# A change to a kernel

A Trainium2 kernel in Tile for eight cores. Each change is traced through the code before it is run; then its result is given, and at the end why.

## The inputs

From the reference program:

~~~python
kernel_name = 'mk_adj_preln_d2_adj_r2_2b9f6e'
~~~

The reference program's inputs, by name, type and shape, before any split over the cores:

~~~text
x: bfloat16 [3327, 256]
adj: bfloat16 [3327, 3327]
L0_gnn_W_sa: bfloat16 [256, 256]
L0_gnn_a_sa: bfloat16 [1, 512]
L0_gnn_W_gcnb: bfloat16 [256, 256]
L0_gnn_b_gcnb: bfloat16 [256]
L0_gnn_Wa: bfloat16 [1, 512]
L0_gnn_ba: bfloat16 [1]
L0_gnn_Wb: bfloat16 [1, 512]
L0_gnn_bb: bfloat16 [1]
L1_gnn_W: bfloat16 [256, 256]
L1_gnn_b: bfloat16 [256]
~~~

## The kernel

This version passes the check below.

~~~python
from concourse import mybir
import concourse.bass as bass
from concourse.masks import make_identity
BF = mybir.dt.bfloat16
F32 = mybir.dt.float32
U16 = mybir.dt.uint16
ALU = mybir.AluOpType
ACT = mybir.ActivationFunctionType
N = 3327
D = 256
R = 416
HX = 262
CH = [(0, 128), (128, 128), (256, 128), (384, 32)]
H1 = 256
W2 = R - H1
EPS = 1e-5
BIG = 32768.0
def input_shard_spec():
    return {}
def kernel(tc, ins, outs):
    with tc.sbuf_pool(name="sb", bufs=1) as sb, tc.psum_pool(name="ps", bufs=1) as ps, tc.manual_schedule():
        def group(name, w):
            return [sb.tile([128, 8, w], BF, name=f"{name}{c}", tag=f"{name}{c}") for c in range(3)] + [
                sb.tile([128, 2, w], BF, name=f"{name}3", tag=f"{name}3")]
        hg, h2g, og = group("hg", HX), group("h2g", D), group("og", D)
        with tc.collective(replica_groups=[list(range(8))], shared_outs=[t[:] for t in hg + h2g + og], sems=12) as cc:
            body(tc, ins, outs, sb, ps, cc, hg, h2g, og)
        out = outs[0]
        sp, act = tc.nc.sync, tc.nc.scalar
        for c in range(3):
            sp.dma_start(out=out[0:7 * R, :].rearrange("(r l) f -> l r f", l=R)[c * 128:(c + 1) * 128],
                         in_=og[c][:, 0:7, :])
            act.dma_start(out=out[2911 + c * 128:2911 + (c + 1) * 128, :], in_=og[c][:, 7, :])
        for r in range(8):
            o = r * R + 384 - (r == 7)
            act.dma_start(out=out[o:o + 32, :].rearrange("(t p) f -> p t f", t=2),
                          in_=og[3][r * 16:(r + 1) * 16, :, :])
def body(tc, ins, outs, sb, ps, cc, hg, h2g, og):
    nc = tc.nc
    x, adj = ins["x"], ins["adj"]
    pe, dve, act, pool, sp = nc.tensor, nc.vector, nc.scalar, nc.gpsimd, nc.sync
    def S(shape, dt, name, tag=None):
        return sb.tile(shape, dt, name=name, tag=tag or name)
    def P(shape, dt, tag, bufs=1):
        return ps.tile(shape, dt, name=f"p_{tag}", tag=tag, bufs=bufs)
    def TR(shape, dt=F32):
        return P(shape, dt, "tr", 3)
    pid = sp.partition_id()
    base = nc.s_assert_within(sp.snap(pid * R - (pid + 1) // 8), 0, N - R,
                               skip_runtime_bounds_check_because="pid is in range(8)")
    rows = S([12, 128], BF, "rows")
    act.dma_start(out=rows[0:4, :], in_=ins["L0_gnn_a_sa"][0, :].rearrange("(q p) -> q p", p=128))
    wsa = S([128, 2, D], BF, "wsa")
    act.dma_start(out=wsa[:], in_=ins["L0_gnn_W_sa"].rearrange("(k p) o -> p k o", p=128))
    act.dma_start(out=rows[4:8, :], in_=ins["L0_gnn_Wa"][0, :].rearrange("(q p) -> q p", p=128))
    act.dma_start(out=rows[8:12, :], in_=ins["L0_gnn_Wb"][0, :].rearrange("(q p) -> q p", p=128))
    dum = S([1, 1], F32, "dum")
    dve.memset(dum[:], 0.0)
    act.activation(dum[:], dum[:], ACT.Exp)
    xo = S([128, 4, D], BF, "xo")
    sp.dma_start(out=xo[:, 0:3, :], in_=x[bass.ds(base, 384), :].rearrange("(c p) f -> p c f", p=128))
    sp.dma_start(out=xo[:32, 3, :], in_=x[bass.ds(base + 384, 32), :])
    A = [S([104, 4, 832], BF, f"A{b}") for b in range(4)]
    for b in range(4):
        segs = [(0, 832 * b, 832)] if b < 3 else [(0, 2496, 416), (417, 2912, 415)]
        for o, s, n in segs:
            sp.dma_start(out=A[b][:, :, o:o + n],
                         in_=adj[bass.ds(base, R), s:s + n].rearrange("(c p) f -> p c f", p=104))
    wb = S([128, 2, 258], BF, "wb")
    sp.dma_start(out=wb[:, :, 0:D], in_=ins["L0_gnn_W_gcnb"].rearrange("(k p) o -> p k o", p=128))
    brow = S([1, 258], BF, "brow")
    sp.dma_start(out=brow[:, 0:D], in_=ins["L0_gnn_b_gcnb"][:].rearrange("(a f) -> a f", a=1))
    sp.dma_start(out=brow[:, D:D + 1], in_=ins["L0_gnn_ba"][:].rearrange("(a f) -> a f", a=1))
    sp.dma_start(out=brow[:, D + 1:D + 2], in_=ins["L0_gnn_bb"][:].rearrange("(a f) -> a f", a=1))
    w1 = S([128, 2, D], BF, "w1")
    sp.dma_start(out=w1[:], in_=ins["L1_gnn_W"].rearrange("(k p) o -> p k o", p=128))
    b1bc = S([128, D], BF, "b1bc")
    sp.dma_start(out=b1bc[:], in_=ins["L1_gnn_b"][:].partition_broadcast(128))
    ident = S([128, 128], BF, "ident")
    make_identity(nc, ident[:])
    identf = S([128, 128], F32, "identf")
    make_identity(nc, identf[:])
    ones = S([128, 1], BF, "ones")
    pool.memset(ones[:], 1.0)
    onesf = S([128, 1], F32, "onesf")
    pool.memset(onesf[:], 1.0)
    one_row = S([1, 128], BF, "one_row")
    pool.memset(one_row[:], 1.0)
    zrow = S([1, 512], BF, "zrow")
    pool.memset(zrow[:], 0.0)
    mhalf = S([128, 1], F32, "mhalf")
    pool.memset(mhalf[:], -0.5)
    hx = S([128, 4, HX], BF, "hx")
    pool.memset(hx[:, :, D:D + 2], 1.0)
    pool.memset(A[3][:, :, R:R + 1], 0.0)
    def zero_bank(t):
        pe.matmul(t, zrow[:, 0:128], zrow[:], start=True, stop=False, skip_group_check=True)
    rt = TR([128, 12], BF)
    pe.transpose(rt[:], rows[:], ident[:12, :12])
    rc = S([128, 12], BF, "rc")
    dve.tensor_copy(rc[:], rt[:])
    wT = S([128, 2, D], BF, "wT")
    wtp = TR([128, 2, D], BF)
    for oc in range(2):
        for k in range(2):
            pe.transpose(wtp[:, oc, k * 128:(k + 1) * 128], wsa[:, k, oc * 128:(oc + 1) * 128], ident[:])
    dve.tensor_copy(wT[:], wtp[:])
    abc = S([128, 4, 128], BF, "abc")
    dve.tensor_copy(abc[:], rc[:, 0:4].unsqueeze(2).to_broadcast([128, 4, 128]))
    vps = TR([128, 2, D])
    for s in range(2):
        for oc in range(2):
            pe.matmul(vps[:, s, :], abc[:, 2 * s + oc, :], wT[:, oc, :], start=(oc == 0), stop=(oc == 1))
    vbc = S([128, 2, D], F32, "vbc")
    act.copy(vbc[:], vps[:])
    dve.tensor_copy(wb[:, :, D], rc[:, 4:6])
    dve.tensor_copy(wb[:, :, D + 1], rc[:, 8:10])
    wg = S([128, 2, 2], BF, "wg")
    dve.tensor_copy(wg[:, :, 0], rc[:, 6:8])
    dve.tensor_copy(wg[:, :, 1], rc[:, 10:12])
    xn = S([128, 4, D], F32, "xn")
    scr = S([128, D], F32, "scr")
    st = S([128, 4, 6], F32, "st")
    mv = S([128, 4, 2], F32, "mv")
    rstd = S([128, 4], F32, "rstd")
    nmr = S([128, 4], F32, "nmr")
    sl = S([128, 4], F32, "sl")
    sr = S([128, 4], F32, "sr")
    ve = S([128, 4], F32, "ve")
    def norm_stats(c):
        n = CH[c][1]
        dve.bn_stats(st[:n, c, :], xo[:n, c, :])
        dve.bn_aggr(mv[:n, c, :], st[:n, c, :])
        dve.tensor_scalar(ve[:n, c:c + 1], mv[:n, c, 1:2], EPS, None, op0=ALU.add)
        pool.tensor_tensor(rstd[:n, c:c + 1], ve[:n, c:c + 1], mhalf[:n, :], op=ALU.pow)
    def norm_apply(c):
        n = CH[c][1]
        cs = slice(c, c + 1)
        dve.scalar_tensor_tensor(nmr[:n, cs], mv[:n, c, 0:1], -1.0, rstd[:n, cs], op0=ALU.mult, op1=ALU.mult)
        act.activation(hx[:n, c, 0:D], xo[:n, c, :], ACT.Relu, bias=nmr[:n, cs], scale=rstd[:n, cs])
        dve.tensor_scalar(xn[:n, c, :], xo[:n, c, :], rstd[:n, cs], nmr[:n, cs], op0=ALU.mult, op1=ALU.add)
        dve.scalar_tensor_tensor(scr[:n, :], xn[:n, c, :], 0.0, vbc[:n, 1, :], op0=ALU.max, op1=ALU.mult,
                                 accum_out=sr[:n, cs])
        dve.tensor_scalar(hx[:n, c, D + 2:D + 4].bitcast(F32), sr[:n, cs], -0.99, None, op0=ALU.mult)
        act.activation(hx[:n, c, D + 4:D + 6].bitcast(F32), sr[:n, cs], ACT.Exp, scale=-0.01)
    norm_stats(0)
    norm_stats(1)
    norm_apply(0)
    norm_stats(2)
    norm_apply(1)
    norm_stats(3)
    norm_apply(2)
    norm_apply(3)
    def bcast(cc, dst, src, c, sem):
        if c < 3:
            inc = cc.remote_dma_broadcast_einops(dst[c][:].bitcast(U16), src[:, c, :].bitcast(U16), remote_sem=sem,
                                                 repeat="R p f -> S p R f")
        else:
            inc = cc.remote_dma_broadcast_einops(dst[3][:].bitcast(U16).rearrange("p t f -> p (t f)"),
                                                 src[:32, 3, :].bitcast(U16),
                                                 remote_sem=sem, repeat="R (t p) f -> S (R p) (t f)",
                                                 sizes=dict(t=2))
        cc.wait_inc(sem, inc, acquire=[dst[c][:]])
    sems = cc.sems
    for c in range(4):
        bcast(cc, hg, hx, c, sems[c])
    prs = {}
    for b in range(4):
        for c in range(3):
            prs[(b, c)] = [(2 * b, c), (2 * b + 1, c)]
    prs[(None, 3)] = [(0, 3), (1, 3)]
    Ar = S([104, 4, 2, 8, 16], BF, "Ar")
    def gather_rem(b):
        src = A[b][:].rearrange("i c (r l) -> i c r l", l=R)
        for t in range(2):
            lo = 384 + 16 * t
            pool.tensor_copy(Ar[:, :, t, 2 * b:2 * b + 2, :], src[:, :, :, lo:lo + 16])
    adjT, mT = {}, {}
    def transp(key, eng):
        b, _ = key
        tp = TR([128, 2, 512], BF)
        for k, (r, c) in enumerate(prs[key]):
            for ci in range(4):
                if c < 3:
                    off = (r % 2) * R + c * 128
                    src = A[b][:, ci, off:off + 128]
                else:
                    src = Ar[:, ci, r, :, :].rearrange("i r l -> i (r l)")
                pe.transpose(tp[:, k, ci * 104:(ci + 1) * 104], src, ident[:104, :104])
        at = S([128, 2, R], BF, f"adjT{b}_{c}")
        if eng is act:
            act.copy(at[:], tp[:, :, 0:R])
        else:
            dve.tensor_copy(at[:], tp[:, :, 0:R])
        mt = S([128, 2, R], BF, f"mT{b}_{c}")
        dve.tensor_scalar(mt[:], at[:], 0.0, -BIG, op0=ALU.is_equal, op1=ALU.mult)
        adjT[key], mT[key] = at, mt
    cu = S([128, 4], F32, "cu")
    sln = S([128, R], F32, "sln")
    def left_scores():
        for c, (o, n) in enumerate(CH):
            dve.scalar_tensor_tensor(scr[:n, :], xn[:n, c, :], 0.0, vbc[:n, 0, :], op0=ALU.max, op1=ALU.mult,
                                     accum_out=sl[:n, c:c + 1])
        slp = TR([128, R])
        slb = S([128, 4, 128], F32, "slb")
        for c, (o, n) in enumerate(CH):
            dve.tensor_copy(slb[:n, c, :], sl[:n, c:c + 1].to_broadcast([n, 128]))
            pe.matmul(slp[:, o:o + n], slb[:n, c, :], identf[:n, :n], start=True, stop=True)
        act.mul(sln[:], slp[:], -0.99)
        for c, (o, n) in enumerate(CH):
            act.activation(cu[:n, c:c + 1], sl[:n, c:c + 1], ACT.Exp, scale=0.01)
    hT = S([128, 2, R], BF, "hT")
    def own_hT():
        tp = TR([128, 2, 512], BF)
        for d in range(2):
            for c, (o, n) in enumerate(CH):
                pe.transpose(tp[:, d, o:o + n], hx[:n, c, d * 128:(d + 1) * 128], ident[:n, :n])
        act.copy(hT[:], tp[:, :, 0:R])
    bank = {}
    for t in ("A1", "A2", "E2"):
        bank[t] = P([128, 512], F32, t)
        zero_bank(bank[t][:])
    for i in range(3):
        transp((0, i), act)
    left_scores()
    own_hT()
    engs = [act, dve, act, dve, act, act, dve, act, dve]
    i = 0
    for b in range(1, 4):
        for c in range(3):
            transp((b, c), engs[i])
            i += 1
    for b in range(4):
        gather_rem(b)
    transp((None, 3), act)
    seq = [(b, c) for c in range(3) for b in range(4)] + [(None, 3)]
    hv = [S([128, 8, 258], BF, f"hv{c}", f"A{c}") for c in range(3)] + [S([128, 2, 258], BF, "hv3")]
    A1 = bank["A1"][:].rearrange("p (d n) -> p d n", d=2)
    A2 = bank["A2"][:, 0:2 * W2].rearrange("p (d n) -> p d n", d=2)
    E1 = [P([128, 512], F32, f"E1{c}") for c in range(2)]
    E2 = bank["E2"][:, 0:2 * W2].rearrange("p (d n) -> p d n", d=2)
    T2 = bank["E2"][:, 2 * W2:3 * W2]
    e1, e2 = {}, {}
    def weights(s, lo, n, store):
        key = seq[s]
        w = sb.tile([128, 2, n], F32, name="w", tag=f"w{lo}", bufs=3)
        for k, (r, c) in enumerate(prs[key]):
            dve.scalar_tensor_tensor(w[:, k, :], sln[:, lo:lo + n], hg[c][:, r, D + 2:D + 4].bitcast(F32),
                                     mT[key][:, k, lo:lo + n], op0=ALU.add, op1=ALU.min)
        e = sb.tile([128, 2, n], BF, name="e", tag=f"e{lo}", bufs=6 if lo == 0 else 11)
        act.activation(e[:], w[:], ACT.Exp)
        store[s] = e
    def values(s):
        for r, c in prs[seq[s]]:
            pool.tensor_scalar(hv[c][:, r, :], hg[c][:, r, 0:258], hg[c][:, r, D + 4:D + 6].bitcast(F32), 1.0,
                               op0=ALU.mult, op1=ALU.mult)
    def agg_a(s, dst, lo, n):
        key = seq[s]
        for k, (r, c) in enumerate(prs[key]):
            for d in range(2):
                pe.matmul(dst[:, d, :], hg[c][:, r, d * 128:(d + 1) * 128], adjT[key][:, k, lo:lo + n],
                          start=False, stop=False, skip_group_check=True)
    def agg_e1(s):
        for k, (r, c) in enumerate(prs[seq[s]]):
            for i in range(2):
                pe.matmul(E1[i][:, 0:258], e1[s][:, k, i * 128:(i + 1) * 128], hv[c][:, r, :],
                          start=(s == 0 and k == 0), stop=(s == 12 and k == 1))
    def agg_e2(s):
        for k, (r, c) in enumerate(prs[seq[s]]):
            for d in range(2):
                pe.matmul(E2[:, d, :], hv[c][:, r, d * 128:(d + 1) * 128], e2[s][:, k, :],
                          start=False, stop=False, skip_group_check=True)
    def sum_e2(ss):
        g = 0
        for s in ss:
            for k, (r, c) in enumerate(prs[seq[s]]):
                pe.matmul(T2[32 * g:32 * g + 1, :], hv[c][:, r, D:D + 1], e2[s][:, k, :],
                          start=False, stop=False, skip_group_check=True, tile_position=(0, 32 * g))
                g += 1
    AT = S([128, 2, R], BF, "AT")
    x05 = S([128, 4, D], F32, "x05")
    t1 = S([128, 4, D], F32, "t1")
    g = S([128, 4, 2], F32, "g")
    ET = S([128, 2, R], BF, "ET")
    x1 = S([128, 4, D], F32, "x1")
    y = S([128, 4, D], F32, "y")
    h2 = S([128, 4, D], BF, "h2")
    st2 = S([128, 4, 6], F32, "st2")
    mv2 = S([128, 4, 2], F32, "mv2")
    ve2 = S([128, 4], F32, "ve2")
    rs2 = S([128, 4], F32, "rs2")
    nm2 = S([128, 4], F32, "nm2")
    ca = S([128, 4], F32, "ca")
    def gcn_branch(c):
        o, n = CH[c]
        xb = TR([128, 258])
        for d in range(2):
            pe.matmul(xb[:n, :], AT[:, d, o:o + n], wb[:, d, :], start=(d == 0), stop=False, skip_group_check=True)
        pe.matmul(xb[:n, :], one_row[:, :n], brow[:], start=False, stop=False, skip_group_check=True)
        for d in range(2):
            pe.matmul(xb[:n, D:D + 2], hT[:, d, o:o + n], wg[:, d, :], start=False, stop=(d == 1),
                      skip_group_check=True)
        act.activation(g[:n, c, :], xb[:n, D:D + 2], ACT.Tanh, scale=0.5)
        dve.tensor_scalar(g[:n, c, :], g[:n, c, :], 0.5, 0.5, op0=ALU.mult, op1=ALU.add)
        dve.tensor_scalar(t1[:n, c, :], xb[:n, 0:D], g[:n, c, 1:2], None, op0=ALU.mult)
    def gate(c, total):
        n = CH[c][1]
        cs = slice(c, c + 1)
        dve.scalar_tensor_tensor(ca[:n, cs], cu[:n, cs], EPS, total, op0=ALU.mult, op1=ALU.add)
        dve.reciprocal(ca[:n, cs], ca[:n, cs])
        dve.tensor_tensor(ca[:n, cs], g[:n, c, 0:1], ca[:n, cs], op=ALU.mult)
    def attn_branch(c):
        o, n = CH[c]
        cs = slice(c, c + 1)
        xa = TR([128, D])
        for d in range(2):
            pe.matmul(xa[:n, :], ET[:, d, o:o + n], wsa[:, d, :], start=(d == 0), stop=(d == 1))
        dve.scalar_tensor_tensor(y[:n, c, :], xa[:n, :], ca[:n, cs], t1[:n, c, :], op0=ALU.mult, op1=ALU.add)
        act.activation(y[:n, c, :], y[:n, c, :], ACT.Tanh, scale=0.5)
    def norm2(c):
        n = CH[c][1]
        cs = slice(c, c + 1)
        dve.scalar_tensor_tensor(x1[:n, c, :], y[:n, c, :], 0.5, x05[:n, c, :], op0=ALU.mult, op1=ALU.add)
        dve.bn_stats(st2[:n, c, :], x1[:n, c, :])
        dve.bn_aggr(mv2[:n, c, :], st2[:n, c, :])
        dve.tensor_scalar(ve2[:n, cs], mv2[:n, c, 1:2], EPS, None, op0=ALU.add)
        pool.tensor_tensor(rs2[:n, cs], ve2[:n, cs], mhalf[:n, :], op=ALU.pow)
    def norm2_apply(c):
        n = CH[c][1]
        cs = slice(c, c + 1)
        dve.scalar_tensor_tensor(nm2[:n, cs], mv2[:n, c, 0:1], -1.0, rs2[:n, cs], op0=ALU.mult, op1=ALU.mult)
        act.activation(h2[:n, c, :], x1[:n, c, :], ACT.Relu, bias=nm2[:n, cs], scale=rs2[:n, cs])
        bcast(cc, h2g, h2, c, sems[4 + c])
    LAG = 3
    n2 = 0
    for s in range(13 + LAG):
        if s < 13:
            weights(s, 0, H1, e1)
            values(s)
            agg_a(s, A1, 0, H1)
        if s == 12:
            act.copy(AT[:, :, 0:H1], A1)
        if s >= 4 and n2 < 9:
            weights(n2, H1, W2, e2)
            n2 += 1
        if s >= LAG:
            agg_e1(s - LAG)
    pool.tensor_scalar(x05[:, 0:2, :], xo[:, 0:2, :], 0.5, 1.0, op0=ALU.add, op1=ALU.mult)
    esb = S([128, 2, D], BF, "esb")
    act.copy(esb[:, 0, :], E1[0][:, 0:D])
    dve.tensor_copy(esb[:, 1, :], E1[1][:, 0:D])
    gcn_branch(0)
    gcn_branch(1)
    for c in range(2):
        gate(c, E1[c][:, D:D + 1])
    def a2e2(s):
        if s < 13:
            agg_a(s, A2, H1, W2)
        if s >= LAG:
            agg_e2(s - LAG)
            if (s - LAG) % 2 == 1:
                sum_e2([s - LAG - 1, s - LAG])
            elif s - LAG == 12:
                sum_e2([12])
    for s in range(2):
        a2e2(s)
    for c in range(2):
        tp = TR([128, 2, 128], BF)
        for d in range(2):
            pe.transpose(tp[:, d, :], esb[:, c, d * 128:(d + 1) * 128], ident[:])
        if c == 0:
            act.copy(ET[:, :, 0:128], tp[:])
        else:
            dve.tensor_copy(ET[:, :, 128:256], tp[:])
    for s in range(2, 5):
        a2e2(s)
    attn_branch(0)
    attn_branch(1)
    weights(9, H1, W2, e2)
    norm2(0)
    norm2(1)
    weights(10, H1, W2, e2)
    for s in range(5, 10):
        a2e2(s)
    norm2_apply(0)
    norm2_apply(1)
    pool.tensor_scalar(x05[:, 2:3, :], xo[:, 2:3, :], 0.5, 1.0, op0=ALU.add, op1=ALU.mult)
    pool.tensor_scalar(x05[:32, 3:4, :], xo[:32, 3:4, :], 0.5, 1.0, op0=ALU.add, op1=ALU.mult)
    weights(11, H1, W2, e2)
    weights(12, H1, W2, e2)
    for s in range(10, 13):
        a2e2(s)
    act.copy(AT[:, :, H1:R], A2)
    for s in range(13, 13 + LAG):
        a2e2(s)
    t2s = S([128, W2], F32, "t2s")
    act.copy(ET[:, :, H1:R], E2)
    dve.tensor_copy(t2s[:], T2)
    gcn_branch(2)
    gcn_branch(3)
    for c in (2, 3):
        o, n = CH[c]
        tcol = TR([128, 1])
        pe.matmul(tcol[:n, :], t2s[:, o - H1:o - H1 + n], onesf[:], start=True, stop=True)
        gate(c, tcol[:n, :])
    attn_branch(2)
    attn_branch(3)
    dp = TR([128, 512])
    zero_bank(dp[:])
    for q in range(0, 13, 2):
        gi = 0
        for s in seq[q:q + 2]:
            for k in range(2):
                pe.matmul(dp[32 * gi:32 * gi + 1, 0:R], ones[:], mT[s][:, k, :], start=False, stop=False,
                          skip_group_check=True, tile_position=(0, 32 * gi))
                gi += 1
    norm2(2)
    norm2(3)
    norm2_apply(2)
    norm2_apply(3)
    degr = S([128, R], F32, "degr")
    act.mul(degr[:], dp[:, 0:R], 1.0 / BIG)
    deg = S([128, 4], F32, "deg")
    dinv = S([128, 4], F32, "dinv")
    deg1 = S([128, 4], F32, "deg1")
    dg = S([128, 4, 128], BF, "dg")
    dcol = TR([128, 4])
    for c, (o, n) in enumerate(CH):
        pe.matmul(dcol[:n, c:c + 1], degr[:, o:o + n], onesf[:], start=True, stop=True)
    for c, (o, n) in enumerate(CH):
        cs = slice(c, c + 1)
        dve.tensor_scalar(deg[:n, cs], dcol[:n, cs], 26.0 * 128.0, 1.0, op0=ALU.add, op1=ALU.max)
        dve.reciprocal(dinv[:n, cs], deg[:n, cs])
        dve.tensor_scalar(deg1[:n, cs], deg[:n, cs], 1.0, None, op0=ALU.add)
        pool.tensor_scalar(dg[:n, c, :n], ident[:n, :n], deg1[:n, cs], 1.0, op0=ALU.mult, op1=ALU.mult)
    CT = S([128, 2, R], BF, "CT")
    ob = S([128, 4, D], BF, "ob")
    z = S([128, 4, D], F32, "z", "xn")
    HALF = [(0, H1), (H1, R)]
    C = [[P([128, 512], F32, t) for t in tt] for tt in (("A1", "E10"), ("E11", "A2"))]
    def agg2(hf, s, k, start=False, stop=False):
        lo, hi = HALF[hf]
        r, c = prs[seq[s]][k]
        for d in range(2):
            pe.matmul(C[hf][d][:, 0:hi - lo], h2g[c][:, r, d * 128:(d + 1) * 128], adjT[seq[s]][:, k, lo:hi],
                      start=start, stop=stop, skip_group_check=True)
    def own2(hf):
        lo, hi = HALF[hf]
        for c in (2 * hf, 2 * hf + 1):
            o, n = CH[c]
            for d in range(2):
                pe.matmul(C[hf][d][:, o - lo:o - lo + n], h2[:n, c, d * 128:(d + 1) * 128], dg[:n, c, :n],
                          start=False, stop=False, skip_group_check=True)
    for s in range(8):
        for k in range(2):
            for hf in range(2):
                agg2(hf, s, k, start=(s == 0 and k == 0))
    own2(0)
    own2(1)
    for hf, (lo, hi) in enumerate(HALF):
        for s in range(8, 13):
            for k in range(2):
                agg2(hf, s, k, stop=(s == 12))
        act.copy(CT[:, 0, lo:hi], C[hf][0][:, 0:hi - lo])
        dve.tensor_copy(CT[:, 1, lo:hi], C[hf][1][:, 0:hi - lo])
        if hf == 0:
            continue
        for c in range(4):
            o, n = CH[c]
            zp = TR([128, D])
            for d in range(2):
                pe.matmul(zp[:n, :], CT[:, d, o:o + n], w1[:, d, :], start=(d == 0), stop=(d == 1))
            dve.scalar_tensor_tensor(z[:n, c, :], zp[:n, :], dinv[:n, c:c + 1], b1bc[:n, :],
                                     op0=ALU.mult, op1=ALU.add)
            dve.scalar_tensor_tensor(ob[:n, c, :], z[:n, c, :], 0.0, x1[:n, c, :], op0=ALU.max, op1=ALU.add)
            bcast(cc, og, ob, c, sems[8 + c])
~~~

## The check

Each version is built for the chip and then run in the instruction-level simulator with its race detector on. The run must end, and the outputs must be finite and agree with the reference within bounds. A version can fail by a data race, a semaphore race, a deadlock, NaN or inf, wrong values, a read of memory that it has not written, or a refusal by the build. The simulator fills memory that was never written with NaN and refuses most reads of bytes that still belong to an earlier tile. Tile gives a tile its slot at its first write; tiles of one tag take their slots in the order in which the code first writes them, while other ready work may be reordered; a deadlock over slots is found when the kernel is built. The race detector takes semaphore waits and drains, with what follows from them, as order. Queue order serves between TensorE's matmuls and transposes, except in the row-tile case below; on another engine it does not order a compute instruction's write after an earlier compute instruction's read, whatever the distance. It also counts as data races, when nothing orders them, two engines on one PSUM bank and 32-partition quadrant, reads included; two matmuls from different row tiles of one tiling mode into one bank and quadrant; and two Pool instructions in which different Q7 cores both read or both write the same 16 partitions, the cores being counted from each operand's start partition. A wait on an engine's compute instruction covers its earlier compute instructions. Most reads of SBUF or PSUM bytes last written under another tensor's name are refused, padding included.

## Change 1, to the kernel above

~~~diff
--- before.py
+++ after.py
@@ -61,21 +61,27 @@
     sp.dma_start(out=xo[:, 0:3, :], in_=x[bass.ds(base, 384), :].rearrange("(c p) f -> p c f", p=128))
     sp.dma_start(out=xo[:32, 3, :], in_=x[bass.ds(base + 384, 32), :])
     A = [S([104, 4, 832], BF, f"A{b}") for b in range(4)]
-    for b in range(4):
+    pool.memset(A[3][:, :, R:R + 1], 0.0)
+    def load_adj(b):
         segs = [(0, 832 * b, 832)] if b < 3 else [(0, 2496, 416), (417, 2912, 415)]
         for o, s, n in segs:
             sp.dma_start(out=A[b][:, :, o:o + n],
                          in_=adj[bass.ds(base, R), s:s + n].rearrange("(c p) f -> p c f", p=104))
+    load_adj(0)
+    load_adj(1)
     wb = S([128, 2, 258], BF, "wb")
-    sp.dma_start(out=wb[:, :, 0:D], in_=ins["L0_gnn_W_gcnb"].rearrange("(k p) o -> p k o", p=128))
     brow = S([1, 258], BF, "brow")
-    sp.dma_start(out=brow[:, 0:D], in_=ins["L0_gnn_b_gcnb"][:].rearrange("(a f) -> a f", a=1))
-    sp.dma_start(out=brow[:, D:D + 1], in_=ins["L0_gnn_ba"][:].rearrange("(a f) -> a f", a=1))
-    sp.dma_start(out=brow[:, D + 1:D + 2], in_=ins["L0_gnn_bb"][:].rearrange("(a f) -> a f", a=1))
     w1 = S([128, 2, D], BF, "w1")
-    sp.dma_start(out=w1[:], in_=ins["L1_gnn_W"].rearrange("(k p) o -> p k o", p=128))
     b1bc = S([128, D], BF, "b1bc")
-    sp.dma_start(out=b1bc[:], in_=ins["L1_gnn_b"][:].partition_broadcast(128))
+    def late_loads():
+        load_adj(2)
+        load_adj(3)
+        sp.dma_start(out=wb[:, :, 0:D], in_=ins["L0_gnn_W_gcnb"].rearrange("(k p) o -> p k o", p=128))
+        sp.dma_start(out=brow[:, 0:D], in_=ins["L0_gnn_b_gcnb"][:].rearrange("(a f) -> a f", a=1))
+        sp.dma_start(out=brow[:, D:D + 1], in_=ins["L0_gnn_ba"][:].rearrange("(a f) -> a f", a=1))
+        sp.dma_start(out=brow[:, D + 1:D + 2], in_=ins["L0_gnn_bb"][:].rearrange("(a f) -> a f", a=1))
+        sp.dma_start(out=w1[:], in_=ins["L1_gnn_W"].rearrange("(k p) o -> p k o", p=128))
+        sp.dma_start(out=b1bc[:], in_=ins["L1_gnn_b"][:].partition_broadcast(128))
     ident = S([128, 128], BF, "ident")
     make_identity(nc, ident[:])
     identf = S([128, 128], F32, "identf")
@@ -92,7 +98,6 @@
     pool.memset(mhalf[:], -0.5)
     hx = S([128, 4, HX], BF, "hx")
     pool.memset(hx[:, :, D:D + 2], 1.0)
-    pool.memset(A[3][:, :, R:R + 1], 0.0)
     def zero_bank(t):
         pe.matmul(t, zrow[:, 0:128], zrow[:], start=True, stop=False, skip_group_check=True)
     rt = TR([128, 12], BF)
@@ -106,18 +111,13 @@
             pe.transpose(wtp[:, oc, k * 128:(k + 1) * 128], wsa[:, k, oc * 128:(oc + 1) * 128], ident[:])
     dve.tensor_copy(wT[:], wtp[:])
     abc = S([128, 4, 128], BF, "abc")
-    dve.tensor_copy(abc[:], rc[:, 0:4].unsqueeze(2).to_broadcast([128, 4, 128]))
+    act.copy(abc[:], rc[:, 0:4].unsqueeze(2).to_broadcast([128, 4, 128]))
     vps = TR([128, 2, D])
     for s in range(2):
         for oc in range(2):
             pe.matmul(vps[:, s, :], abc[:, 2 * s + oc, :], wT[:, oc, :], start=(oc == 0), stop=(oc == 1))
     vbc = S([128, 2, D], F32, "vbc")
     act.copy(vbc[:], vps[:])
-    dve.tensor_copy(wb[:, :, D], rc[:, 4:6])
-    dve.tensor_copy(wb[:, :, D + 1], rc[:, 8:10])
-    wg = S([128, 2, 2], BF, "wg")
-    dve.tensor_copy(wg[:, :, 0], rc[:, 6:8])
-    dve.tensor_copy(wg[:, :, 1], rc[:, 10:12])
     xn = S([128, 4, D], F32, "xn")
     scr = S([128, D], F32, "scr")
     st = S([128, 4, 6], F32, "st")
@@ -151,6 +151,11 @@
     norm_stats(3)
     norm_apply(2)
     norm_apply(3)
+    dve.tensor_copy(wb[:, :, D], rc[:, 4:6])
+    dve.tensor_copy(wb[:, :, D + 1], rc[:, 8:10])
+    wg = S([128, 2, 2], BF, "wg")
+    dve.tensor_copy(wg[:, :, 0], rc[:, 6:8])
+    dve.tensor_copy(wg[:, :, 1], rc[:, 10:12])
     def bcast(cc, dst, src, c, sem):
         if c < 3:
             inc = cc.remote_dma_broadcast_einops(dst[c][:].bitcast(U16), src[:, c, :].bitcast(U16), remote_sem=sem,
@@ -164,6 +169,9 @@
     sems = cc.sems
     for c in range(4):
         bcast(cc, hg, hx, c, sems[c])
+    after_sends = S([32, 1], F32, "after_sends")
+    sp.dma_start(out=after_sends[:], in_=hx[0:32, 3, D + 4:D + 6].bitcast(F32))
+    late_loads()
     prs = {}
     for b in range(4):
         for c in range(3):
@@ -220,21 +228,19 @@
     for t in ("A1", "A2", "E2"):
         bank[t] = P([128, 512], F32, t)
         zero_bank(bank[t][:])
-    for i in range(3):
-        transp((0, i), act)
+    seq = [(b, c) for b in range(4) for c in range(3)] + [(None, 3)]
+    evac = [act, act, act, dve, act, dve, act, dve, act, dve, act, dve, act]
+    def transp_step(p):
+        if p in (3, 5, 8, 11):
+            gather_rem((3, 5, 8, 11).index(p))
+        transp(seq[p], evac[p])
+    for p in range(3):
+        transp_step(p)
     left_scores()
     own_hT()
-    engs = [act, dve, act, dve, act, act, dve, act, dve]
-    i = 0
-    for b in range(1, 4):
-        for c in range(3):
-            transp((b, c), engs[i])
-            i += 1
-    for b in range(4):
-        gather_rem(b)
-    transp((None, 3), act)
-    seq = [(b, c) for c in range(3) for b in range(4)] + [(None, 3)]
-    hv = [S([128, 8, 258], BF, f"hv{c}", f"A{c}") for c in range(3)] + [S([128, 2, 258], BF, "hv3")]
+    for p in range(3, 6):
+        transp_step(p)
+    hv = [S([128, 8, 258], BF, f"hv{c}", f"A{c}" if c < 2 else None) for c in range(3)] + [S([128, 2, 258], BF, "hv3")]
     A1 = bank["A1"][:].rearrange("p (d n) -> p d n", d=2)
     A2 = bank["A2"][:, 0:2 * W2].rearrange("p (d n) -> p d n", d=2)
     E1 = [P([128, 512], F32, f"E1{c}") for c in range(2)]
@@ -243,11 +249,11 @@
     e1, e2 = {}, {}
     def weights(s, lo, n, store):
         key = seq[s]
-        w = sb.tile([128, 2, n], F32, name="w", tag=f"w{lo}", bufs=3)
+        w = sb.tile([128, 2, n], F32, name="w", tag=f"w{lo}", bufs=2)
         for k, (r, c) in enumerate(prs[key]):
             dve.scalar_tensor_tensor(w[:, k, :], sln[:, lo:lo + n], hg[c][:, r, D + 2:D + 4].bitcast(F32),
                                      mT[key][:, k, lo:lo + n], op0=ALU.add, op1=ALU.min)
-        e = sb.tile([128, 2, n], BF, name="e", tag=f"e{lo}", bufs=6 if lo == 0 else 11)
+        e = sb.tile([128, 2, n], BF, name="e", tag=f"e{lo}", bufs=6 if lo == 0 else 13)
         act.activation(e[:], w[:], ACT.Exp)
         store[s] = e
     def values(s):
@@ -334,13 +340,15 @@
     LAG = 3
     n2 = 0
     for s in range(13 + LAG):
+        if 3 <= s < 10:
+            transp_step(s + 3)
         if s < 13:
             weights(s, 0, H1, e1)
             values(s)
             agg_a(s, A1, 0, H1)
         if s == 12:
             act.copy(AT[:, :, 0:H1], A1)
-        if s >= 4 and n2 < 9:
+        if s >= 2 and n2 < 13:
             weights(n2, H1, W2, e2)
             n2 += 1
         if s >= LAG:
@@ -376,18 +384,14 @@
         a2e2(s)
     attn_branch(0)
     attn_branch(1)
-    weights(9, H1, W2, e2)
     norm2(0)
     norm2(1)
-    weights(10, H1, W2, e2)
     for s in range(5, 10):
         a2e2(s)
     norm2_apply(0)
     norm2_apply(1)
     pool.tensor_scalar(x05[:, 2:3, :], xo[:, 2:3, :], 0.5, 1.0, op0=ALU.add, op1=ALU.mult)
     pool.tensor_scalar(x05[:32, 3:4, :], xo[:32, 3:4, :], 0.5, 1.0, op0=ALU.add, op1=ALU.mult)
-    weights(11, H1, W2, e2)
-    weights(12, H1, W2, e2)
     for s in range(10, 13):
         a2e2(s)
     act.copy(AT[:, :, H1:R], A2)
@@ -438,11 +442,12 @@
     z = S([128, 4, D], F32, "z", "xn")
     HALF = [(0, H1), (H1, R)]
     C = [[P([128, 512], F32, t) for t in tt] for tt in (("A1", "E10"), ("E11", "A2"))]
+    seq2 = [(b, c) for c in range(3) for b in range(4)] + [(None, 3)]
     def agg2(hf, s, k, start=False, stop=False):
         lo, hi = HALF[hf]
-        r, c = prs[seq[s]][k]
-        for d in range(2):
-            pe.matmul(C[hf][d][:, 0:hi - lo], h2g[c][:, r, d * 128:(d + 1) * 128], adjT[seq[s]][:, k, lo:hi],
+        r, c = prs[seq2[s]][k]
+        for d in range(2):
+            pe.matmul(C[hf][d][:, 0:hi - lo], h2g[c][:, r, d * 128:(d + 1) * 128], adjT[seq2[s]][:, k, lo:hi],
                       start=start, stop=stop, skip_group_check=True)
     def own2(hf):
         lo, hi = HALF[hf]
~~~

### Trace

1. Hunks in order.
   - Adjacency loads: the `A[3]` memset moves ahead of the loads, and only `load_adj(0)` and `load_adj(1)` stay early. `late_loads()` holds A2, A3, `wb`, `brow`, `w1`, `b1bc`.
   - `abc` is copied by ACT instead of DVE.
   - The `wb` columns 256 and 257 and `wg` move after `norm_apply(3)`.
   - New tile `after_sends` [32,1] F32 with an SP DMA from `hx`, then `late_loads()`.
   - `seq` becomes b-major; `evac` and `transp_step` replace the transpose block. Six transposes come before the loop, the rest inside it.
   - `hv2` leaves tag `A2`.
   - `w` goes to 2 buffers, tag `e256` to 13. Second-half weights start at `s >= 2`, all 13 in the loop, and four later calls go.
   - `seq2` keeps the c-major order for layer two.

2. Memset against loads of `A[3]`. The memset writes column 416. The loads write 0..415 (`(0, 2496, 416)`) and 417..831 (`(417, 2912, 415)`). The bytes are disjoint, so either order leaves column 416 zero, and that is the padding column read by `off = (7 % 2) * 416 + 0`. The first reader, `transp((3, 0))`, comes later.

3. `wb`: is a column lost when the DMA now follows the DVE copies? DVE writes `wb[:, :, D]` and `D + 1`, elements 256 and 257 of each 258. The DMA writes `0:D`, 512-byte runs ending at element 255. Nothing overlaps. `rc` has its own tag and is never rewritten. `wb`, `wg` and `brow` are first read in `gcn_branch`, far after `late_loads()`; `w1` and `b1bc` later still. Every one is written under its own name before its read.

4. `act.copy(abc[:], rc[:, 0:4].unsqueeze(2).to_broadcast(...))`: the operand has partitions from dim 0, then steps 1 and 0, SBUF to SBUF, bf16. ACT reads and writes SBUF. The producer `rc` is a DVE copy earlier in the code and the consumer is the `vps` matmul before `act.copy(vbc...)`, so ACT does not wait on its own later work.

5. `after_sends`: source `hx[0:32, 3, 260:262].bitcast(F32)` is [32,1]. Its byte offset is (3*262+260)*2 = 2092, a multiple of 4. Those 32 partitions are written by `act.activation(hx[:n, c, D + 4:D + 6]...)` with c=3, n=32. Both sides are F32, so there is no cast, which the Trainium skill ties to the GpSimd queue. Nobody reads the tile. The broadcasts read `hx` as well, and two reads do not conflict; `hx` has no later writer. The DMA waits for this core's writes of `hx`, not for a broadcast to arrive, so SP's later loads do not wait for a peer's data through it. The internals of `wait_inc` are not printed. If it does hold SP, it waits on peers' sends, which precede their own late loads, so no ring forms.

6. Transposes, by hand. Before the loop p=0,1,2 are (0,0),(0,1),(0,2). Then p=3 runs `gather_rem(0)` and (1,0); p=4 is (1,1); p=5 runs `gather_rem(1)` and (1,2). In the loop `3 <= s < 10` gives p=6 at s=3 through p=12 at s=9. p=8 (s=5) gathers block 2, p=11 (s=8) gathers block 3, and p=12 reads `Ar` for all eight ranks, filled by then. `evac` has 13 entries and p=12 takes `evac[12]`.
   `weights(s)` needs `mT[seq[s]]`: at s=3 p is already 6, at s=9 it is 12, and s=10..12 need at most 12. Second-half `n2 = s - 2` trails further. All are written first.

7. Slot sharing: can `hv0` be written while `A0` has a reader still to come? `hv0`'s first write is `values(0)`. `A0`'s readers are p=0..2 and `gather_rem(0)`, all before the loop. `hv1`'s first write is `values(1)` with seq[1]=(0,1); `A1`'s readers are p=3..5 and `gather_rem(1)`, also before the loop. `hv2` would have been written at s=2, while `A2` is read until p=8 at s=5, a real cycle; `f"A{c}" if c < 2 else None` gives it tag `hv2`, which removes that cycle.
   Stale bytes in the reused slots: `values` writes all 258 columns of rank r on 128 partitions before `agg_e1` reads them three trips later.

8. Pools with changed counts. `w` with 2: each `w` is read by the ACT Exp right after it, so the third write waits on an earlier Exp. `e0` with 6: `e1[s]` is read at trip s+3, four live. `e256`: n2 runs 0..12 over s=2..14 and the range ends at 15, so all 13 are produced. None needs its slot back before `agg_e2` starts in `a2e2`, because there are 13 buffers. With 11 this would stall ahead of its releases, so the raise matters.

9. PSUM: tags `tr` (3), A1, A2, E2, E10, E11 make eight banks. In-loop transposes use `tr` tiles, each evacuated within `transp` itself, so no held tile starves the rotation. A1 accumulates in its own bank with `zero_bank` before it. E10 and E11 open at `s == 0 and k == 0` and close at 12, independent of key order. Every key occurs once in `seq`, so sums keep their terms. `at` and `mT` stay paired by key.

10. Pool engine: gathers now interleave with `values`. All operands start at partition 0, so core k serves the same 16 partitions in each. The gather's read of A and the later `hv` write into that slot are ordered by the tile release.

11. Space. Net: `hv2` +4128, `w` -2048 and -1280, `e256` +1280, `after_sends` 32, so about +2.1 KB. An approximate total of the listed tiles is 194,500 bytes against about 208 KiB usable, well over 5 KiB of slack.

12. Layer two: `agg2` uses `seq2`, the same 13 keys, with `adjT` kept under unique tags; `stop` stays at s=12. The `dp` loop uses `seq` in pairs and sums all `mT`, and order does not matter there.

13. Weighing: no fault followed from any step. The riskiest new access is `hv` over the A slots with transposes still running in the loop; the p=3..5 preloop and `if c < 2 else None` close it. Next is the 13-buffer `e256`. The forecast is that the version passes, with the unprinted collective waits as the remaining doubt.

Verdict before the run: it passes the check (chance of passing: 85 in 100).

### Result

The version passed the check.

## Why change 1 passed

A near version deadlocked:

~~~text
concourse.bass_interp.DeadlockException: Deadlock detected!
Tile hv0_374 (needed by I-399, InstTensorScalarPtr from kernel.py::262) is waiting for a slot of tag 'A0' of pool 'sb' (bufs=1); all of that tag's slots are held by A0_131.
If the tiles on a line above must be live at the same time, raise bufs= for their tag or give some of them another tag.
Core 0, ins I-400, InstTensorScalarPtr from kernel.py::262 deadlocked waiting for instruction I-399, InstTensorScalarPtr from kernel.py::262 to start in instruction I-400
Core 0, ins I-410, InstTensorScalarPtr from kernel.py::262 deadlocked waiting for instruction I-400, InstTensorScalarPtr from kernel.py::262 to start in instruction I-410
[cut]
~~~

From that version to this one:

~~~diff
--- before.py
+++ after.py
@@ -170,6 +170,6 @@
     for c in range(4):
         bcast(cc, hg, hx, c, sems[c])
-    after_sends = S([32, 2], BF, "after_sends")
-    sp.dma_start(out=after_sends[:], in_=hx[0:32, 3, D + 4:D + 6])
+    after_sends = S([32, 1], F32, "after_sends")
+    sp.dma_start(out=after_sends[:], in_=hx[0:32, 3, D + 4:D + 6].bitcast(F32))
     late_loads()
     prs = {}
@@ -232,7 +232,6 @@
     evac = [act, act, act, dve, act, dve, act, dve, act, dve, act, dve, act]
     def transp_step(p):
-        if p == 9:
-            for b in range(4):
-                gather_rem(b)
+        if p in (3, 5, 8, 11):
+            gather_rem((3, 5, 8, 11).index(p))
         transp(seq[p], evac[p])
     for p in range(3):
~~~

The tightest place is the slot that `hv[0]` and `hv[1]` take over from `A[0]` and `A[1]`: tags `A0` and `A1` have one buffer each, and a tile releases its slot only after its last reader. In the passing version `A[0]`'s readers are the transposes p=0..2 and `gather_rem(0)` at p=3. `A[1]`'s are p=3..5 and `gather_rem(1)` at p=5. All of these are written before the loop whose first trip calls `values(0)`, the first writer of `hv0`.

The near version called all four gathers at `if p == 9`, which is trip s=6. `gather_rem(0)`, a Pool read of `A[0]`, then came after `values(0)` of trip 0, also a Pool instruction, under `tc.manual_schedule()`. The `hv0` write needed the slot, and the slot needed a read queued behind that write. The message says so: `hv0_374`, needed by I-399, waits for tag `A0`, "held by A0_131". It does not name the late reader, but the code leaves only `gather_rem(0)`: the other readers of `A[0]`, the transposes p=0..2, come before the loop in both versions. I-400 and I-410 are stuck behind.

`if p in (3, 5, 8, 11)` removes the cycle. For block 2, `hv2` has its own tag, and no other tile takes tag `A3`, so gathers inside the loop harm nothing. The other lines that differ, the type and shape of `after_sends`, touch no tile of tag `A0`. The rule comes from the code's tags and the message.

On a chip. No chip run of this version is shown, and a pass in the simulator leaves that open.

The trace in hindsight. Step 7 decided it: it listed `A0`'s readers, "p=0..2 and `gather_rem(0)`, all before the loop", and `A1`'s likewise, against `values(0)` and `values(1)`. Step 6 had placed each gather at its p. 

Step 5 left one doubt resting on unprinted lines, whether `wait_inc` holds SP; by default it executes nothing and holds no engine. The run also settles step 8's buffer counts and step 11's space: a recount of the tiles gives about 194,000 bytes, in line with the trace. Step 8's stall with 11 buffers is not run.

To carry over. When, under `tc.manual_schedule()`, a tile takes over another tile's single-buffer tag, list every reader of the old tile, small gathers on the same engine included, and check that each is written before the new tile's first write.
